# A change to a kernel

A Trainium2 kernel in raw Bass. Each change is traced through the code before it is run; then its result is given, and at the end why.

## The inputs

From the reference program:

~~~python
kernel_name = 'mk_conv_preact_d2_conv_nchw16_35c695'
~~~

The reference program's inputs, by name, type and shape:

~~~text
x: float32 [8, 16, 512, 512]
L0_conv_w_fft_real: float32 [16, 16, 3, 3, 3]
L0_conv_w_fft_imag: float32 [16, 16, 3, 3, 3]
L0_conv_rot_w: float32 [3, 16]
L0_conv_rot_b: float32 [3]
L0_conv_bn_gamma: float32 [3]
L0_conv_bn_beta: float32 [3]
L1_conv_weight: float32 [16, 16, 3, 3]
~~~

## The kernel

This version passes the check below.

~~~python
from contextlib import ExitStack
import concourse.bass as bass
from concourse import mybir
F32 = mybir.dt.float32
F16 = mybir.dt.float16
BF16 = mybir.dt.bfloat16
ALU = mybir.AluOpType
ACT = mybir.ActivationFunctionType
AX = mybir.AxisListType
B, C, H, W = 8, 16, 512, 512
P = 128
NPIX = H * W
GROUP = 2
K3 = 27
PITCH = W // 2 + 1
TROWS = H // 4 + 1
FOUT = TROWS * PITCH
FIN = (TROWS + 1) * PITCH + 1
BANK = 512
CB = 2
CH = CB * BANK
NFULL = FOUT // CH
NCH = NFULL + 1
TAIL = FOUT - NFULL * CH
TWIN = FIN - NFULL * CH
ROWS_CH = 4
NS = 6
RING = NS * CH
NP = 3
STEPS = 2 * NCH
THIRD = NCH // NP
AHEAD = 6
LAG = 5
SUM_LAG = 7
PRIMED = 8
LEAD = 8
GN_EPS, BN_EPS = 1e-5, 1e-5
YS = 16.0
WS = 64.0
QS = 1.0 / (2 * YS) ** 2
PXP = NPIX // P
ACHUNK = 2048
NACH = PXP * C // ACHUNK
ASLOTS = 8
AROUND = 4
ABLK = ACHUNK // P
AS = 2.0 ** -8
_COLS = [("mask_g", 128), ("fold", 16), ("gm", 128), ("rep", 128), ("pair", 16), ("id16", 16),
         ("ones", 128), ("id0", 256), ("id1", 256), ("pmask", 2), ("row0", 1), ("rown", 1),
         ("u", 9), ("v", 9), ("cm", 4), ("sm", 3)]
COL = {}
_at = 0
for _n, _w in _COLS:
    COL[_n] = (_at, _at + _w)
    _at += _w
NCONST = _at
def conv_program(nc, x_pix, x_tiles, wf, rotw, small, w1band, consts, out):
    ctx = ExitStack()
    with ctx:
        def sb(name, shape, dt=F32):
            return ctx.enter_context(nc.sbuf_tensor(name, shape, dt))
        def sem(name):
            return ctx.enter_context(nc.semaphore(name))
        img = sb("img", [P, LEAD + FIN + 1])
        nat = sb("nat", [P, 2, RING + 2], F16)
        shf = sb("shf", [P, NS, 2, CH + 2], F16)
        wc = sb("wc", [P, 2, 2, 2, 2, 64], F16)
        cst = sb("cst", [P, NCONST])
        w32 = sb("w32", [P, 256])
        w132 = sb("w132", [P, 256])
        wtmp = sb("wtmp", [P, 256])
        stats = sb("stats", [P, (CB * NFULL + 1) * 6])
        gnp = sb("gnp", [P, 4, B])
        cur = sb("cur", [P, 2, 4])
        sm = sb("sm", [P, 32])
        smallp = sb("smallp", [P, 9])
        rw = sb("rw", [C, 3])
        wfs = sb("wfs", [2 * K3, 256])
        zc = sb("zc", [P, 320])
        zt = sb("zt", [2 * K3, 9 * B])
        zu_ = sb("zu", [2 * K3, 9 * B])
        zero = sb("zero", [P, 16], F16)
        zerof = sb("zerof", [P, PITCH])
        eps = sb("eps", [P, 1])
        ps = ctx.enter_context(nc.psum_tensor("ps", [P, 8, 512], F32))
        ahi = nat.rearrange("p f n -> p (f n)")[:, 0:AROUND * ABLK * (P + 2)].rearrange(
            "p (s k c) -> p s k c", s=AROUND, k=ABLK)
        alo = shf.rearrange("p q f n -> p (q f n)")[:, 0:AROUND * ACHUNK].bitcast(BF16).rearrange(
            "p (s k c) -> p s k c", s=AROUND, k=ABLK)
        taps = nc.dram_tensor("taps_scratch", [B, C, 5, 5, C], F32).ap()
        o = LEAD + AHEAD * CH
        apix = img[:, o:o + ASLOTS * ACHUNK].rearrange("p (s n) -> p s n", s=ASLOTS)
        o += ASLOTS * ACHUNK
        gmask = img[:, o:o + B * P].rearrange("p (b q) -> p b q", b=B)
        o += B * P
        colsum = img[:, o:o + B]
        o += B
        gcol = img[:, o:o + 1]
        o += 1
        gtmp = img[:, o:o + P]
        o += P
        gram = img[0:C, o:o + B * C].rearrange("p (b c) -> p b c", b=B)
        o += B * C
        tapsb = img[0:9 * B, o:o + 256]
        o += 256
        zpad = img[:, o:o + 400]
        def c(name, parts=P):
            a, z = COL[name]
            return cst[0:parts, a:z]
        const_in = sem("const_in")
        primed = sem("primed")
        a_in = [sem(f"a_in{s}") for s in range(ASLOTS)]
        a_gram = sem("a_gram")
        a_hi = sem("a_hi")
        a_lo = sem("a_lo")
        a_zero = sem("a_zero")
        a_part = sem("a_part")
        a_mask = sem("a_mask")
        zpe = sem("zpe")
        zve = sem("zve")
        zac = sem("zac")
        zdma = sem("zdma")
        dve_step = sem("dve_step")
        x_in = [sem(f"x_in{s}") for s in range(NS)]
        w_in = sem("w_in")
        cur_ready = sem("cur_ready")
        y_act = sem("y_act")
        img_wrapped = sem("img_wrapped")
        sums_done = sem("sums_done")
        upper_done = sem("upper_done")
        y_ready = sem("y_ready")
        hi_ready = sem("hi_ready")
        lo_ready = sem("lo_ready")
        shf_in = [sem(f"shf_in{s}") for s in range(NS)]
        w_ready = sem("w_ready")
        pe_done = sem("pe_done")
        evac_done = sem("evac_done")
        st_in = sem("st_in")
        st_pe = sem("st_pe")
        st_var = sem("st_var")
        st_std = sem("st_std")
        out_done = [sem(f"out_done{s}") for s in range(NP)]
        y_raw = sem("y_raw")
        lo_part = sem("lo_part")
        row_done = sem("row_done")
        col_done = sem("col_done")
        pool_step = sem("pool_step")
        passed = sem("passed")
        def hold(eng, signal, value):
            eng.wait_ge(signal, value)
            eng.sem_inc(passed, 1)
        block = ctx.enter_context(nc.Block())
        def step(b, layer, i, r):
            return b * STEPS + layer * NCH + i * NS + r
        def ring(layer, r):
            return (layer * NCH + r) % NS
        def rounds(b, layer, i, r):
            return b * (STEPS // NS) + i + (layer * NCH + r) // NS
        def shf_count(b, layer, i, r):
            s = ring(layer, r)
            each = [(2 if s < NS - 1 else 3) * 16, (1 if s < NS - 1 else 2) * 16]
            used = [len(range(s, NCH, NS)), len(range((s - NCH) % NS, NCH, NS))]
            before = b * (each[0] * used[0] + each[1] * used[1]) + (each[0] * used[0] if layer == 1 else 0)
            return before + each[layer] * (i + r // NS + 1)
        def x_count(b, i, r):
            return 16 * (b * (6 if r % NS < 3 else 5) + i + r // NS + 1)
        def by_act(r):
            return r % 3 == 2
        def width_of(n):
            return TAIL if n == NFULL else CH
        def next_of(b):
            return nc.s_assert_within(b + 1, 1, B - 1, skip_runtime_bounds_check_because="b < B - 1 here")
        def first_of(b):
            return nc.s_assert_within(b - 1, 0, B - 1, skip_runtime_bounds_check_because="b > 0 here")
        @block.sync
        def _(sp):
            for dst, src in ((cst[:, :], consts), (rw[:, :], rotw), (smallp[:, :], small),
                             (wfs[:, :], wf), (w132[:, :], w1band)):
                sp.dma_start(dst, src).then_inc(const_in, 16)
            with sp.Fori(0, B) as b:
                with sp.Fori(0, NACH // ASLOTS) as jj:
                    for s in range(ASLOTS):
                        k = b * NACH + jj * ASLOTS + s
                        hold(sp, a_lo, k + 1)
                        sp.dma_start(apix[:, s, :], x_pix[b, :, bass.ds((jj * ASLOTS + s) * ACHUNK, ACHUNK)]
                                     ).then_inc(a_in[s], 16)
            for n in range(AHEAD):
                sp.dma_start(img[:, LEAD + n * CH:LEAD + (n + 1) * CH], x_tiles[0, :, n * CH:(n + 1) * CH]
                             ).then_inc(x_in[n], 16)
            hold(sp, zve, Z_ZPAD)
            sp.dma_start(taps.rearrange("b c p q o -> (b c) (p q o)"), zpad).then_inc(zdma, 16)
            hold(sp, zdma, 16)
            hold(sp, zve, Z_TAPS)
            def taps_out(b):
                for p_ in range(3):
                    sp.dma_start(taps[b, :, 1 + p_, 1:4, :].rearrange("c q o -> q c o"),
                                 tapsb[9 * b + 3 * p_:9 * b + 3 * p_ + 3, :].rearrange("q (c o) -> q c o", c=C)
                                 ).then_inc(zdma, 16)
            def load_weights(b, parts):
                for half in range(2):
                    for r in range(2):
                        if 2 * half + r not in parts:
                            continue
                        for ci in range(2):
                            g = ((half * 2 + r) * 2 + ci) * C
                            for rows, m in (((r, 4), 0),) if half == 0 else (((2 + r, 2), 0), ((r, 2), 128)):
                                sp.dma_start(w32[g:g + C, m:m + 64 * rows[1]].rearrange("c (a m) -> c a m", m=64),
                                             taps[b, :, rows[0]:rows[0] + rows[1], ci:ci + 4, :].rearrange(
                                                 "c a q o -> c a (q o)")).then_inc(w_in, 16)
            taps_out(0)
            hold(sp, zdma, 16 * 4)
            load_weights(0, range(4))
            for b in range(1, B):
                taps_out(b)
            def load_x(b, i, r, width=CH):
                hold(sp, out_done[r % NP], 16 * (b * THIRD + i * 2 + r // NP + 1))
                n = i * NS + r
                sp.dma_start(img[:, bass.ds(LEAD + n * CH, width)], x_tiles[b, :, bass.ds(n * CH, width)]
                             ).then_inc(x_in[r % NS], 16)
            def make_shifted(b, layer, i, r, last=False):
                s = ring(layer, r)
                base, width = s * CH, (TAIL if last else CH) + 1
                hold(sp, lo_ready, step(b, layer, i, r) + (1 if last else 2))
                if layer == 0:
                    sp.dma_start(shf[64:128, s, :, 0:width], nat[64:128, :, base:base + width]).then_inc(shf_in[s], 16)
                cuts = [0, width] if s < NS - 1 else [0, min(CH - PITCH, width // 2 if last else CH), width]
                for a, z in zip(cuts[:-1], cuts[1:]):
                    src = (base + PITCH + a) % RING
                    sp.dma_start(shf[0:64, s, :, a:z], nat[0:64, :, src:src + z - a]).then_inc(shf_in[s], 16)
            def store(b, i, r, width=CH):
                hold(sp, evac_done, step(b, 1, i, r) + 1 + PRIMED)
                hold(sp, out_done[r % NP], 16 * (b * THIRD + i * 2 + r // NP + THIRD))
                n = i * NS + r
                sp.dma_start(out[b, :, bass.ds(n * CH, width)], img[:, bass.ds(LEAD + n * CH, width)]
                             ).then_inc(out_done[r % NP], 16)
            def store_late(b, k):
                n = NCH - LAG + k
                store(b, 0, n, width_of(n))
            with sp.Fori(0, B) as b:
                for n in range(NS):
                    with sp.If(b > 0):
                        if n < LAG:
                            store_late(first_of(b), n)
                    load_x(b, 0, n + AHEAD)
                    make_shifted(b, 0, 0, n)
                with sp.Fori(1, 4) as i:
                    for r in range(NS):
                        load_x(b, i, r + AHEAD)
                        make_shifted(b, 0, i, r)
                for n in range(24, NCH):
                    if n + AHEAD < NCH:
                        load_x(b, 0, n + AHEAD, CH if n + AHEAD < NFULL else TWIN)
                    make_shifted(b, 0, 0, n, last=(n == NFULL))
                for n in range(NS):
                    make_shifted(b, 1, 0, n)
                    if n < 4:
                        with sp.If(b < B - 1):
                            if n == 0:
                                hold(sp, w_ready, 2 * b + 2)
                                hold(sp, zdma, 16 * (1 + 3 * B))
                            load_weights(next_of(b), (n,))
                    if n >= LAG:
                        store(b, 0, n - LAG)
                with sp.Fori(1, 4) as i:
                    for r in range(NS):
                        make_shifted(b, 1, i, r)
                        if r >= LAG:
                            store(b, i, r - LAG)
                        else:
                            store(b, i - 1, r + NS - LAG)
                for n in range(24, NCH):
                    make_shifted(b, 1, 0, n, last=(n == NFULL))
                    store(b, 0, n - LAG)
                    if NFULL - AHEAD <= n < NFULL:
                        with sp.If(b < B - 1):
                            load_x(next_of(b), 0, n - NFULL + AHEAD)
            for k in range(LAG):
                store_late(B - 1, k)
            for r in range(NP):
                sp.wait_ge(out_done[r], 16 * (B + 1) * THIRD)
        @block.tensor
        def _(pe):
            pe.sem_inc(pe_done, NS)
            pe.sem_inc(a_gram, AROUND)
            pe.wait_ge(a_zero, 1)
            with pe.Fori(0, B // 2) as bb:
                for h in range(2):
                    b = bb * 2 + h
                    accs = [ps[:, 2 * part + h, 0:P + 1] for part in range(2)]
                    pe.wait_ge(a_mask, b + 1)
                    for acc in accs:
                        nc.tensor.matmul(acc, zerof[:, 0:P], zerof[:, 0:P + 1], start=True, stop=False)
                    with pe.Fori(0, NACH // ASLOTS) as jj:
                        for s in range(ASLOTS):
                            pe.wait_ge(a_lo, b * NACH + jj * ASLOTS + s + 1 + ASLOTS)
                            for q in range(ABLK):
                                rhs = ahi[:, s % AROUND, q, 0:P + 1]
                                nc.tensor.matmul(accs[0], ahi[:, s % AROUND, q, 0:P], rhs, start=False, stop=False)
                                mm = nc.tensor.matmul(accs[1], alo[:, s % AROUND, q, :], rhs, start=False, stop=False)
                            mm.then_inc(a_gram, 1)
                    for acc in accs:
                        mm = nc.tensor.matmul(acc, zerof[:, 0:P], zerof[:, 0:P + 1], start=False, stop=True)
                    mm.then_inc(zpe, 1)
            done = B
            def mm(out_, lhs, rhs, last=True):
                m = nc.tensor.matmul(out_, lhs, rhs, start=True, stop=True)
                if last:
                    m.then_inc(zpe, 1)
            pe.wait_ge(const_in, 16 * 5)
            pe.wait_ge(zve, Z_SUMS)
            for h in range(2):
                mm(ps[0:C, 2 + h, 0:512], c("fold"), gmask[:, 4 * h:4 * h + 4, :].rearrange("p b q -> p (b q)"), False)
            mm(ps[0:C, 4, 0:B], c("fold"), colsum)
            pe.wait_ge(zve, Z_MOM)
            mm(ps[0:C, 4, 16:32], c("pair", C), zc[0:C, 0:16])
            pe.wait_ge(zve, Z_WA)
            for b in range(B):
                mm(ps[0:C, 4, 64 + 3 * b:67 + 3 * b], gram[:, b, :], zc[0:C, 72 + 3 * b:75 + 3 * b], b == B - 1)
            pe.wait_ge(zve, Z_FORMS)
            mm(ps[:, 5, 0:72], c("ones", C), zc[0:C, 96:168], False)
            mm(ps[:, 5, 128:152], c("rep", C), zc[0:C, 40:64])
            pe.wait_ge(zve, Z_T)
            mm(ps[0:9 * B, 6, 0:256], zt[:, :], wfs[:, :])
            def chunk(b, layer, i, r, width=CH, last=False):
                t = step(b, layer, i, r)
                s = ring(layer, r)
                pe.wait_ge(lo_ready, t + (1 if last else 2))
                pe.wait_ge(evac_done, t + 1 - NP + PRIMED)
                pe.wait_ge(shf_in[s], shf_count(b, layer, i, r))
                if layer == 1:
                    pe.wait_ge(upper_done, b * NCH + i * NS + r + 1)
                for q in range((width + BANK - 1) // BANK):
                    w = min(BANK, width - q * BANK)
                    k = 0
                    for whl, xhl in ((0, 0), (1, 0), (0, 1)):
                        for dj in range(2):
                            for kind in range(2):
                                at_ = q * BANK + dj
                                tiles = shf[:, s, xhl, at_:at_ + w] if kind else \
                                    nat[:, xhl, s * CH + at_:s * CH + at_ + w]
                                done = nc.tensor.matmul(
                                    ps[64 * kind:64 * kind + 64, CB * (s % NP) + q, 0:w],
                                    wc[:, layer, whl, kind, dj, :], tiles, start=(k == 0), stop=(k == 5))
                            k += 1
                done.then_inc(pe_done, 1)
            with pe.Fori(0, B) as b:
                for layer in range(2):
                    if layer == 1:
                        pe.wait_ge(st_in, b + 1)
                        nc.tensor.matmul(ps[:, 6, 0:2], c("gm"), sm[:, 2:4], start=True, stop=True).then_inc(st_pe, 1)
                    hold(pe, w_ready, 2 * b + layer + 2)
                    with pe.Fori(0, 5) as i:
                        for r in range(NS):
                            chunk(b, layer, i, r)
                    for n in range(30, NCH):
                        chunk(b, layer, 0, n, width_of(n), last=(n == NFULL))
        @block.scalar
        def _(act):
            act.sem_inc(evac_done, PRIMED)
            with act.Fori(0, B) as b:
                with act.Fori(0, NACH // ASLOTS) as jj:
                    for s in range(ASLOTS):
                        act.wait_ge(a_in[s], 16 * (b * (NACH // ASLOTS) + jj + 1))
                        act.wait_ge(a_gram, b * NACH + jj * ASLOTS + s + 1)
                        nc.scalar.activation(ahi[:, s % AROUND, :, 0:P], apix[:, s, :].rearrange("p (k c) -> p k c", c=P),
                                             ACT.Identity, scale=AS).then_inc(a_hi, 1)
            act.wait_ge(zve, Z_VAR)
            nc.scalar.activation(zc[0:C, 64:72], zc[0:C, 32:40], ACT.Sqrt).then_inc(zac, 1)
            act.wait_ge(zve, Z_BNVAR)
            nc.scalar.activation(zc[:, 176:179], zc[:, 172:175], ACT.Sqrt).then_inc(zac, 1)
            act.wait_ge(zve, Z_ANGLE)
            nc.scalar.activation(zc[:, 232:240], zc[:, 224:232], ACT.Tanh).then_inc(zac, 1)
            act.wait_ge(zve, Z_COSARG)
            nc.scalar.activation(zc[:, 248:256], zc[:, 240:248], ACT.Sin).then_inc(zac, 1)
            act.wait_ge(zve, Z_PHASE)
            nc.scalar.activation(zc[:, 272:288], zc[:, 256:272], ACT.Sin).then_inc(zac, 1)
            def y0(b, i, r, width=CH):
                if by_act(r):
                    if type(i) is int and i == 0 and r == 2:
                        act.wait_ge(cur_ready, b + 1)
                    hold(act, x_in[r % NS], x_count(b, i, r))
                    chunk = img[:, bass.ds(LEAD + (i * NS + r) * CH, width)]
                    nc.scalar.activation(chunk, chunk, ACT.Identity, bias=cur[:, 0, 3:4], scale=cur[:, 0, 1:2]
                                         ).then_inc(y_act, 1)
            def round_hi(b, layer, i, r, width=CH):
                t = step(b, layer, i, r)
                s = ring(layer, r)
                act.wait_ge(y_ready, t + 1)
                hold(act, pe_done, t + 1)
                nc.scalar.activation(nat[:, 0, s * CH:s * CH + width],
                                     img[:, bass.ds(LEAD + (i * NS + r) * CH, width)], ACT.Identity
                                     ).then_inc(hi_ready, 1)
            def evacuate(b, layer, i, r, width=CH):
                hold(act, pe_done, step(b, layer, i, r) + 1 + NS)
                at_ = CB * (ring(layer, r) % NP)
                banks = ps[:, at_:at_ + CB, :].rearrange("p a b -> p (a b)")
                nc.scalar.activation(img[:, bass.ds(LEAD + (i * NS + r) * CH, width)], banks[:, 0:width],
                                     ACT.Identity, bias=cur[:, layer, 0:1], scale=1.0 / (YS * WS)
                                     ).then_inc(evac_done, 1)
            with act.Fori(0, B) as b:
                for layer in range(2):
                    for n in range(NS):
                        if layer == 0 and n == 0:
                            y0(b, 0, 2)
                        round_hi(b, layer, 0, n)
                        if n >= LAG:
                            evacuate(b, layer, 0, n - LAG)
                        elif layer == 0:
                            with act.If(b > 0):
                                evacuate(first_of(b), 1, 0, NCH - LAG + n, width_of(NCH - LAG + n))
                        if layer == 0 and n > 0:
                            y0(b, 0, n + 2)
                    with act.Fori(1, 5) as i:
                        for r in range(NS):
                            round_hi(b, layer, i, r)
                            if r >= LAG:
                                evacuate(b, layer, i, r - LAG)
                            else:
                                evacuate(b, layer, i - 1, r + NS - LAG)
                            if layer == 0:
                                y0(b, i, r + 2)
                    for n in range(30, NCH):
                        round_hi(b, layer, 0, n, TWIN if n == NFULL else CH)
                        evacuate(b, layer, 0, n - LAG)
                        if layer == 0 and n + 2 < NCH:
                            y0(b, 0, n + 2, TWIN if n + 2 == NFULL else CH)
                    if layer == 0:
                        for n in range(NCH - LAG, NCH):
                            evacuate(b, 0, 0, n, width_of(n))
                        act.wait_ge(st_var, b + 1)
                        nc.scalar.activation(sm[:, 8:9], sm[:, 6:7], ACT.Sqrt, bias=eps[:, 0:1], scale=-QS
                                             ).then_inc(st_std, 1)
            for n in range(NCH - LAG, NCH):
                evacuate(B - 1, 1, 0, n, width_of(n))
        @block.gpsimd
        def _(pool):
            G = nc.gpsimd
            img_rows = img[:, LEAD:LEAD + TROWS * PITCH].rearrange("p (r s) -> p r s", s=PITCH)
            early = (NFULL - 1) * CH // PITCH
            def wrap(b, k, a, z):
                G.tensor_tensor(z, a, z, ALU.add).then_inc(pool_step, 1)
                hold(pool, pool_step, 6 * b + 2 * k + 1)
                return G.tensor_copy(a, z)
            with pool.Fori(0, B) as b:
                for k, (lo, hi) in enumerate(((0, early), (early, TROWS))):
                    pool.wait_ge(sums_done, 2 * b + k + 1)
                    wrap(b, k, img_rows[:, lo:hi, 0], img_rows[:, lo:hi, PITCH - 1]).then_inc(pool_step, 1)
                pool.wait_ge(pool_step, 6 * b + 4)
                wrap(b, 2, img_rows[:, 0, :], img_rows[:, TROWS - 1, :]).then_inc(pool_step, 1)
                pool.wait_ge(pool_step, 6 * b + 6)
                pool.sem_inc(img_wrapped, 1)
        @block.vector
        def _(ve):
            V = nc.vector
            ve.sem_inc(a_lo, ASLOTS)
            ve.sem_inc(a_mask, 2)
            ve.sem_inc(w_ready, 1)
            for r in range(NP):
                ve.sem_inc(out_done[r], 16 * THIRD)
            V.memset(zero[:, :], 0.0)
            V.memset(ahi[:, :, :, P:P + 1], 1.0)
            V.memset(zerof[:, :], 0.0).then_inc(a_zero, 1)
            V.memset(img[:, 0:LEAD], 0.0).then_inc(dve_step, 1)
            V.memset(eps[:, :], GN_EPS * QS).then_inc(dve_step, 1)
            ve.wait_ge(const_in, 16 * 5)
            with ve.Fori(0, B // 2) as bb:
                for h in range(2):
                    b = bb * 2 + h
                    with ve.Fori(0, NACH // ASLOTS) as jj:
                        for s in range(ASLOTS):
                            ve.wait_ge(a_hi, b * NACH + jj * ASLOTS + s + 1)
                            V.scalar_tensor_tensor(alo[:, s % AROUND, :, :], apix[:, s, :].rearrange("p (k c) -> p k c", c=P),
                                                   AS, ahi[:, s % AROUND, :, 0:P], ALU.mult, ALU.subtract).then_inc(a_lo, 1)
                    ve.wait_ge(zpe, b + 1)
                    V.tensor_copy(gtmp, ps[:, h, 0:P]).then_inc(a_part, 1)
                    V.tensor_copy(gcol[:, 0:1], ps[:, h, P:P + 1]).then_inc(a_part, 1)
                    ve.wait_ge(a_part, 3 * b + 2)
                    V.scalar_tensor_tensor(gtmp, ps[:, 2 + h, 0:P], 2.0, gtmp, ALU.mult, ALU.add).then_inc(a_part, 1)
                    V.tensor_tensor(colsum[:, bass.ds(b, 1)], ps[:, 2 + h, P:P + 1], gcol[:, 0:1], ALU.add)
                    hold(ve, a_part, 3 * b + 3)
                    V.tensor_tensor(gmask[:, bass.ds(b, 1), :].rearrange("p b q -> p (b q)"), gtmp,
                                    c("mask_g"), ALU.mult).then_inc(a_mask, 1)
            count = [0]
            def link(ins):
                count[0] += 1
                ins.then_inc(zve, 1)
                ve.wait_ge(zve, count[0])
                return count[0]
            pe_steps = [B]
            act_steps = [0]
            def after_pe():
                pe_steps[0] += 1
                ve.wait_ge(zpe, pe_steps[0])
            def after_act():
                act_steps[0] += 1
                ve.wait_ge(zac, act_steps[0])
            def at(k, n):
                assert k == n, (k, n)
            link(V.memset(zpad, 0.0))
            ve.wait_ge(a_mask, B + 2)
            at(link(V.tensor_scalar(colsum, colsum, 1.0 / (AS * NPIX), None, ALU.mult)), Z_SUMS)
            after_pe()
            for hh in range(2):
                link(V.tensor_reduce(gram[:, 4 * hh:4 * hh + 4, :],
                                     ps[0:C, 2 + hh, :].rearrange("p (b k c) -> p b c k", b=4, k=8),
                                     AX.X, ALU.add))
            link(V.tensor_scalar(gram, gram, 1.0 / (AS * AS * NPIX), None, ALU.mult))
            link(V.tensor_copy(zc[0:C, 0:8], ps[0:C, 4, 0:8]))
            diag = wtmp[0:C, 0:B * C].rearrange("p (b c) -> p b c", b=B)
            link(V.tensor_tensor(diag, gram, c("id16", C).unsqueeze(1).to_broadcast([C, B, C]), ALU.mult))
            n = link(V.tensor_reduce(zc[0:C, 8:16], diag, AX.X, ALU.add))
            at(n, Z_MOM)
            after_pe()
            gmean, var, std, inv = zc[0:C, 40:48], zc[0:C, 32:40], zc[0:C, 64:72], zc[0:C, 16:24]
            tmp = zc[0:C, 24:32]
            link(V.tensor_copy(gmean, ps[0:C, 4, 16:24]))
            link(V.tensor_tensor(tmp, gmean, gmean, ALU.mult))
            link(V.tensor_tensor(var, ps[0:C, 4, 24:32], tmp, ALU.subtract))
            at(link(V.tensor_scalar(var, var, GN_EPS, None, ALU.add)), Z_VAR)
            def newton(inv, std, var, tmp):
                link(V.reciprocal(inv, std))
                link(V.tensor_tensor(tmp, inv, inv, ALU.mult))
                link(V.tensor_tensor(tmp, tmp, var, ALU.mult))
                link(V.tensor_scalar(tmp, tmp, -0.5, 1.5, ALU.mult, ALU.add))
                link(V.tensor_tensor(inv, inv, tmp, ALU.mult))
            after_act()
            newton(inv, std, var, tmp)
            link(V.tensor_scalar(zc[0:C, 48:56], inv, YS, None, ALU.mult))
            link(V.tensor_tensor(tmp, inv, var, ALU.mult))
            link(V.tensor_scalar(zc[0:C, 56:64], tmp, WS, None, ALU.mult))
            wa = zc[0:C, 72:96].rearrange("p (b o) -> p b o", o=3)
            for k in range(3):
                n = link(V.tensor_scalar(wa[:, :, k], inv, rw[:, k:k + 1], None, ALU.mult))
            at(n, Z_WA)
            forms = zc[0:C, 96:168].rearrange("p (f b o) -> p f b o", f=3, o=3)
            link(V.tensor_tensor(tmp, zc[0:C, 0:8], gmean, ALU.subtract))
            for k in range(3):
                link(V.tensor_tensor(forms[:, 1, :, k], wa[:, :, k], zc[0:C, 0:8], ALU.mult))
                link(V.tensor_tensor(forms[:, 2, :, k], wa[:, :, k], tmp, ALU.mult))
            after_pe()
            at(link(V.tensor_tensor(zc[0:C, 96:120], zc[0:C, 72:96], ps[0:C, 4, 64:88], ALU.mult)), Z_FORMS)
            after_pe()
            q = zc[:, 96:168]
            link(V.tensor_copy(q, ps[:, 5, 0:72]))
            link(V.tensor_copy(gnp[:, 0:3, :], ps[:, 5, 128:152].rearrange("p (f b) -> p f b", f=3)))
            link(V.scalar_tensor_tensor(gnp[:, 3, :], gnp[:, 0, :], -1.0, gnp[:, 1, :], ALU.mult, ALU.mult))
            qz, qm, qs = q[:, 0:24], q[:, 24:48], q[:, 48:72]
            def bo(a):
                return a.rearrange("p (b o) -> p b o", o=3)
            def ob(a):
                return a.rearrange("p (b o) -> p o b", o=3)
            link(V.tensor_tensor(qm, qm, qm, ALU.mult))
            link(V.tensor_tensor(qz, qz, qm, ALU.subtract))
            for k in range(3):
                link(V.tensor_scalar(bo(qs)[:, :, k], bo(qs)[:, :, k], smallp[:, k:k + 1], None, ALU.add))
            zm = zc[:, 168:171]
            link(V.tensor_reduce(zm, ob(qs), AX.X, ALU.add))
            link(V.tensor_scalar(zm, zm, 1.0 / B, None, ALU.mult))
            for k in range(3):
                link(V.tensor_scalar(bo(qs)[:, :, k], bo(qs)[:, :, k], zm[:, k:k + 1], None, ALU.subtract))
            link(V.tensor_tensor(qm, qs, qs, ALU.mult))
            link(V.tensor_tensor(qz, qz, qm, ALU.add))
            bv = zc[:, 172:175]
            link(V.tensor_reduce(bv, ob(qz), AX.X, ALU.add))
            at(link(V.tensor_scalar(bv, bv, 1.0 / B, BN_EPS, ALU.mult, ALU.add)), Z_BNVAR)
            after_act()
            bi = zc[:, 180:183]
            newton(bi, zc[:, 176:179], bv, zc[:, 184:187])
            link(V.tensor_tensor(bi, bi, smallp[:, 3:6], ALU.mult))
            for k in range(3):
                link(V.tensor_scalar(bo(qs)[:, :, k], bo(qs)[:, :, k], bi[:, k:k + 1], smallp[:, 6 + k:7 + k],
                                     ALU.mult, ALU.add))
            at(link(V.tensor_reduce(zc[:, 224:232], bo(qs), AX.X, ALU.add)), Z_ANGLE)
            after_act()
            pi = 3.141592653589793
            at(link(V.tensor_scalar(zc[:, 240:248], zc[:, 232:240], pi / 4, pi / 2, ALU.mult, ALU.add)), Z_COSARG)
            after_act()
            link(V.tensor_scalar(zc[:, 256:264], zc[:, 248:256], 2 * pi / 3, None, ALU.mult))
            at(link(V.tensor_scalar(zc[:, 264:272], zc[:, 248:256], -2 * pi / 3, pi / 2, ALU.mult, ALU.add)), Z_PHASE)
            after_act()
            s1, c1 = zc[:, 272:280], zc[:, 280:288]
            s2, c2, s3, c3 = zc[:, 192:200], zc[:, 200:208], zc[:, 208:216], zc[:, 216:224]
            t8 = zc[:, 288:296]
            link(V.tensor_tensor(s2, s1, c1, ALU.mult))
            link(V.tensor_scalar(s2, s2, 2.0, None, ALU.mult))
            link(V.tensor_tensor(c2, c1, c1, ALU.mult))
            link(V.tensor_scalar(c2, c2, 2.0, -1.0, ALU.mult, ALU.add))
            link(V.tensor_tensor(s3, s2, c1, ALU.mult))
            link(V.tensor_tensor(t8, c2, s1, ALU.mult))
            link(V.tensor_tensor(s3, s3, t8, ALU.add))
            link(V.tensor_tensor(c3, c2, c1, ALU.mult))
            link(V.tensor_tensor(t8, s2, s1, ALU.mult))
            link(V.tensor_tensor(c3, c3, t8, ALU.subtract))
            n2 = 2 * K3
            cf, sf = zc[0:n2, 96:104], zc[0:n2, 104:112]
            cm, smk = c("cm", n2), c("sm", n2)
            link(V.tensor_scalar(cf, c1[0:n2, :], cm[:, 1:2], cm[:, 0:1], ALU.mult, ALU.add))
            link(V.scalar_tensor_tensor(cf, c2[0:n2, :], cm[:, 2:3], cf, ALU.mult, ALU.add))
            link(V.scalar_tensor_tensor(cf, c3[0:n2, :], cm[:, 3:4], cf, ALU.mult, ALU.add))
            link(V.tensor_scalar(sf, s1[0:n2, :], smk[:, 0:1], None, ALU.mult))
            link(V.scalar_tensor_tensor(sf, s2[0:n2, :], smk[:, 1:2], sf, ALU.mult, ALU.add))
            link(V.scalar_tensor_tensor(sf, s3[0:n2, :], smk[:, 2:3], sf, ALU.mult, ALU.add))
            ztb, zu = zt.rearrange("p (b t) -> p b t", t=9), zu_.rearrange("p (b t) -> p b t", t=9)
            def by_image(a):
                return a.unsqueeze(2).to_broadcast([n2, B, 9])
            def by_tap(a):
                return a.unsqueeze(1).to_broadcast([n2, B, 9])
            link(V.tensor_tensor(ztb, by_image(cf), by_tap(c("u", n2)), ALU.mult))
            link(V.tensor_tensor(zu, by_image(sf), by_tap(c("v", n2)), ALU.mult))
            n = link(V.tensor_tensor(ztb, ztb, zu, ALU.add))
            at(n, Z_T)
            after_pe()
            at(link(V.tensor_copy(tapsb, ps[0:9 * B, 6, 0:256])), Z_TAPS)
            V.tensor_scalar(w132[:, :], w132[:, :], WS, None, ALU.mult).then_inc(dve_step, 1)
            PER_IMAGE = 3 + 1 + 2 + 3 + 1 + 3
            mark = [0]
            def chain(ins, b):
                mark[0] += 1
                ins.then_inc(dve_step, 1)
                ve.wait_ge(dve_step, b * PER_IMAGE + mark[0] + 3)
            def weights(b, layer, w):
                chain(V.scalar_tensor_tensor(wtmp[:, :], c("id0" if layer == 0 else "id1"), cur[:, layer, 2:3], w,
                                             ALU.mult, ALU.add), b)
                for kind in range(2):
                    src = wtmp[:, 128 * kind:128 * kind + 128].rearrange("p (a d m) -> p a d m", a=2, d=2)
                    hi, lo = [wc[:, layer, part, kind].rearrange("p d (a m) -> p a d m", a=2) for part in range(2)]
                    chain(V.tensor_copy(hi, src), b)
                    ins = V.tensor_tensor(lo, src, hi, ALU.subtract)
                ins.then_inc(w_ready, 1)
            def normalize(dst, src, layer):
                return V.tensor_scalar(dst, src, cur[:, layer, 0:1], cur[:, layer, 1:2], ALU.subtract, ALU.mult)
            def split_lo(b, layer, i, r, width=CH):
                s = ring(layer, r)
                ve.wait_ge(hi_ready, step(b, layer, i, r) + 1)
                lo = V.tensor_tensor(nat[:, 1, s * CH:s * CH + width],
                                     img[:, bass.ds(LEAD + (i * NS + r) * CH, width)],
                                     nat[:, 0, s * CH:s * CH + width], ALU.subtract)
                if s == 0:
                    lo.then_inc(lo_part, 1)
                    ve.wait_ge(lo_part, rounds(b, layer, i, r) + 1)
                    V.tensor_copy(nat[:, :, RING:RING + 1], nat[:, :, 0:1]).then_inc(lo_ready, 1)
                else:
                    lo.then_inc(lo_ready, 1)
            def y0(b, i, r, width=CH):
                if by_act(r):
                    return
                ve.wait_ge(x_in[r % NS], x_count(b, i, r))
                chunk = img[:, bass.ds(LEAD + (i * NS + r) * CH, width)]
                normalize(chunk, chunk, 0).then_inc(y_raw, 1)
            def zero_edge(b, i, r, last=False):
                n = i * NS + r
                rows = 3 if last else ROWS_CH
                if by_act(r):
                    ve.wait_ge(y_act, b * THIRD + i * 2 + r // 3 + 1)
                else:
                    ve.wait_ge(y_raw, 2 * (b * THIRD + i * 2 + r // 3) + r % 3 + 1)
                if type(n) is int and n == 0:
                    V.tensor_copy(img[:, LEAD + 1:LEAD + PITCH], zerof[:, 1:PITCH])
                if last:
                    V.tensor_copy(img[:, LEAD + FOUT + 1:LEAD + FOUT + PITCH], zerof[:, 1:PITCH])
                edge = img[:, bass.ds(LEAD + n * (ROWS_CH * PITCH), (rows - 1) * PITCH + 1)]
                V.tensor_copy(edge[:, 0:(rows - 1) * PITCH + 1:PITCH], zero[:, 0:rows]).then_inc(y_ready, 1)
            def mask_row(b, first):
                at_ = LEAD + (0 if first else FOUT - PITCH)
                V.tensor_scalar(img[:, at_:at_ + PITCH], img[:, at_:at_ + PITCH],
                                c("row0" if first else "rown"), None, ALU.mult).then_inc(row_done, 1)
                hold(ve, row_done, 2 * b + (1 if first else 2))
            def mask_columns(b, i, r, last=False):
                ve.wait_ge(evac_done, step(b, 0, i, r) + 1 + PRIMED)
                if last:
                    mask_row(b, False)
                rows = 2 if last else ROWS_CH
                pairs = img[:, bass.ds(LEAD - 1 + (i * NS + r) * (ROWS_CH * PITCH), rows * PITCH)].rearrange(
                    "p (k s) -> p k s", s=PITCH)[:, :, 0:2]
                V.tensor_tensor(pairs, pairs, c("pmask").unsqueeze(1).to_broadcast([P, rows, 2]),
                                ALU.mult).then_inc(col_done, 1)
            def sum_x1(b, i, r, width=CH):
                n = i * NS + r
                ve.wait_ge(col_done, b * NCH + n + 1)
                for k in range((width + BANK - 1) // BANK):
                    w = min(BANK, width - BANK * k)
                    ins = V.bn_stats(stats[:, bass.ds((n * CB + k) * 6, 6)],
                                     img[:, bass.ds(LEAD + n * CH + BANK * k, w)])
                return ins
            def y1(b, i, r, width=CH):
                chunk = img[:, bass.ds(LEAD + (i * NS + r) * CH, width)]
                normalize(chunk, chunk, 1).then_inc(y_ready, 1)
            def copy_upper(b, i, r, width=CH, last=False):
                s = ring(1, r)
                ve.wait_ge(lo_ready, step(b, 1, i, r) + (1 if last else 2))
                V.tensor_copy(shf[64:128, s, :, 0:width + 1], nat[64:128, :, s * CH:s * CH + width + 1]
                              ).then_inc(upper_done, 1)
            def step0(b, i, r, last=False):
                mask_columns(b, i, r - SUM_LAG)
                y0(b, i, r, TWIN if last else CH)
                sum_x1(b, i, r - SUM_LAG)
                zero_edge(b, i, r, last)
                split_lo(b, 0, i, r - 1)
            with ve.Fori(0, B) as b:
                mark[0] = 0
                V.tensor_copy(cur[:, 0, :], gnp[:, :, bass.ds(b, 1)].rearrange("p f b -> p (f b)")
                              ).then_inc(cur_ready, 1)
                ve.wait_ge(cur_ready, b + 1)
                for n in range(SUM_LAG):
                    y0(b, 0, n)
                    if n > 0:
                        split_lo(b, 0, 0, n - 1)
                    zero_edge(b, 0, n)
                    if n == 1:
                        ve.wait_ge(w_in, 16 * 12 * (b + 1))
                        weights(b, 0, w32[:, :])
                ve.wait_ge(evac_done, step(b, 0, 0, 0) + 1 + PRIMED)
                mask_row(b, True)
                with ve.Fori(0, 4) as i:
                    for r in range(SUM_LAG, SUM_LAG + NS):
                        step0(b, i, r)
                step0(b, 0, 31)
                step0(b, 0, 32, last=True)
                split_lo(b, 0, 0, NFULL, TWIN)
                for n in range(NCH - SUM_LAG, NFULL - 1):
                    mask_columns(b, 0, n)
                    ins = sum_x1(b, 0, n)
                ins.then_inc(sums_done, 1)
                mask_columns(b, 0, NFULL - 1)
                mask_columns(b, 0, NFULL, last=True)
                sum_x1(b, 0, NFULL - 1)
                sum_x1(b, 0, NFULL, TAIL).then_inc(sums_done, 1)
                hold(ve, sums_done, 2 * b + 2)
                chain(V.bn_aggr(sm[:, 2:4], stats[:, :]), b)
                V.scalar_tensor_tensor(sm[:, 3:4], sm[:, 2:3], sm[:, 2:3], sm[:, 3:4], ALU.mult, ALU.add
                                       ).then_inc(st_in, 1)
                mean, neg, var, q, inv, two_q = cur[:, 1, 0:1], sm[:, 6:7], sm[:, 7:8], sm[:, 8:9], sm[:, 9:10], sm[:, 10:11]
                ve.wait_ge(st_pe, b + 1)
                chain(V.tensor_copy(mean, ps[:, 6, 0:1]), b)
                V.scalar_tensor_tensor(neg, mean, mean, ps[:, 6, 1:2], ALU.mult, ALU.subtract).then_inc(st_var, 1)
                ve.wait_ge(st_var, b + 1)
                chain(V.tensor_scalar(var, neg, -QS, GN_EPS * QS, ALU.mult, ALU.add), b)
                ve.wait_ge(st_std, b + 1)
                chain(V.reciprocal(inv, q), b)
                chain(V.scalar_tensor_tensor(two_q, inv, var, q, ALU.mult, ALU.add), b)
                chain(V.reciprocal(cur[:, 1, 1:2], two_q), b)
                ve.wait_ge(img_wrapped, b + 1)
                y1(b, 0, 0)
                y1(b, 0, 1)
                split_lo(b, 1, 0, 0)
                split_lo(b, 1, 0, 1)
                chain(V.tensor_scalar(cur[:, 1, 2:3], two_q, YS * WS, None, ALU.mult), b)
                weights(b, 1, w132[:, :])
                y1(b, 0, 2)
                copy_upper(b, 0, 0)
                y1(b, 0, 3)
                per_image = mark[0]
                for n in range(2, NS):
                    split_lo(b, 1, 0, n)
                    y1(b, 0, n + 2)
                    copy_upper(b, 0, n - 1)
                with ve.Fori(1, 5) as i:
                    for r in range(NS):
                        split_lo(b, 1, i, r)
                        y1(b, i, r + 2)
                        copy_upper(b, i, r - 1)
                split_lo(b, 1, 0, 30)
                y1(b, 0, NFULL, TWIN)
                copy_upper(b, 0, 29)
                for n in (31, 32):
                    split_lo(b, 1, 0, n, TWIN if n == NFULL else CH)
                    copy_upper(b, 0, n - 1)
                copy_upper(b, 0, NFULL, TAIL, last=True)
            assert per_image == PER_IMAGE, (per_image, PER_IMAGE)
Z_ZPAD = 1
Z_SUMS = 2
Z_MOM = Z_SUMS + 4 + 2
Z_VAR = Z_MOM + 4
Z_WA = Z_VAR + 5 + 3 + 3
Z_FORMS = Z_WA + 1 + 6 + 1
Z_BNVAR = Z_FORMS + 3 + 2 + 3 + 2 + 3 + 2 + 2
Z_ANGLE = Z_BNVAR + 5 + 1 + 3 + 1
Z_COSARG = Z_ANGLE + 1
Z_PHASE = Z_COSARG + 2
Z_T = Z_PHASE + 10 + 6 + 3
Z_TAPS = Z_T + 1
def row_first(band):
    import numpy as np
    return np.ascontiguousarray(band.reshape(P, 2, 2, 2, 32).transpose(0, 1, 3, 2, 4)).reshape(P, 256)
def constants():
    import numpy as np
    k = np.zeros((P, NCONST), np.float32)
    def put(name, a):
        lo, hi = COL[name]
        a = np.asarray(a, np.float32)
        k[0:a.shape[0], lo:hi] = a.reshape(a.shape[0], hi - lo)
    p = np.arange(P)
    ch = p % C
    put("mask_g", (p[:, None] // C) == (p[None, :] // C))
    put("fold", ch[:, None] == np.arange(C)[None, :])
    put("gm", (ch[:, None] // GROUP == ch[None, :] // GROUP) * (FOUT / (GROUP * NPIX)))
    put("rep", np.arange(C)[:, None] == ch[None, :])
    c16 = np.arange(C)
    put("pair", (c16[:, None] // GROUP == c16[None, :] // GROUP) / GROUP)
    put("id16", np.eye(C))
    put("ones", np.ones((P, P)))
    half, r, ci = p // 64, p // 32 % 2, p // 16 % 2
    id0, id1 = np.zeros((P, 2, 2, 64)), np.zeros((P, 2, 2, 64))
    for kind in range(2):
        rows0 = 2 * (half if kind == 0 else 1 - half) + r
        rows1 = 2 * (half if kind == 0 else 1 - half) + 1 - r
        for dj in range(2):
            for m in range(64):
                a, e, o_ = m // 32, m // 16 % 2, m % 16
                id0[:, kind, dj, m] = (ch == o_) & (rows0 == 2 - a) & (2 * dj + ci == 2 - e)
                id1[:, kind, dj, m] = (ch == o_) & (rows1 == 1 + a) & (2 * dj + 1 - ci == 1 + e)
    put("id0", row_first(id0))
    put("id1", row_first(id1))
    put("pmask", np.stack([ci == 1, ci == 0], 1))
    put("row0", (half == 1) & (r == 0))
    put("rown", ~((half == 1) & (r == 0)))
    f = np.array([0, 1, -1])
    f1, f2, f3 = (a.ravel() for a in np.meshgrid(f, f, f, indexing="ij"))
    fs = f1 + f2 + f3
    pp, qq = np.meshgrid(np.arange(3), np.arange(3), indexing="ij")
    ang = 2 * np.pi / 3 * (f1[:, None] + f2[:, None] * pp.ravel() + f3[:, None] * qq.ravel())
    g = WS / K3
    put("u", np.concatenate([np.cos(ang), -np.sin(ang)]) * g)
    put("v", np.concatenate([np.sin(ang), np.cos(ang)]) * g)
    put("cm", np.tile(np.abs(fs)[:, None] == np.arange(4), (2, 1)))
    put("sm", np.tile((np.abs(fs)[:, None] == np.arange(1, 4)) * np.sign(fs)[:, None], (2, 1)))
    return k
def lay_out(x, wr, wi, rot_w, rot_b, gamma, beta, w1):
    import numpy as np
    x = np.asarray(x)
    x_pix = np.ascontiguousarray(x.reshape(B, C, P, PXP).transpose(0, 2, 3, 1)).reshape(B, P, PXP * C)
    t = np.zeros((B, P, FIN), np.float32)
    rows = np.zeros((B, 4, 2, C, TROWS + 1, PITCH), np.float32)
    rows[:, :, :, :, 1:TROWS, 1:] = x.reshape(B, C, H // 4, 4, W // 2, 2).transpose(0, 3, 5, 1, 2, 4)
    t[:, :, 0:FIN - 1] = rows.reshape(B, P, FIN - 1)
    wf = np.concatenate([np.asarray(a).reshape(C, C, K3).transpose(2, 1, 0).reshape(K3, C * C) for a in (wr, wi)])
    small = np.ascontiguousarray(np.broadcast_to(
        np.concatenate([np.asarray(rot_b), np.asarray(gamma), np.asarray(beta)])[None, :], (P, 9)))
    w1 = np.asarray(w1)
    band = np.zeros((2, 2, 2, C, 2, 2, 2, 2, C), np.float32)
    for half in range(2):
        for r in range(2):
            for ci in range(2):
                for kind in range(2):
                    row = 2 * (half if kind == 0 else 1 - half) + 1 - r
                    for dj in range(2):
                        col = 2 * dj + 1 - ci
                        for a in range(2):
                            for e in range(2):
                                if 0 <= row - a < 3 and 0 <= col - e < 3:
                                    band[half, r, ci, :, kind, dj, a, e, :] = w1[:, :, 2 - (row - a), 2 - (col - e)].T
    return {"x_pix": x_pix, "x_tiles": t, "wf": np.ascontiguousarray(wf),
            "rotw": np.ascontiguousarray(np.asarray(rot_w).T), "small": small, "w1band": row_first(band),
            "consts": constants()}
def kernel(x, L0_conv_w_fft_real, L0_conv_w_fft_imag, L0_conv_rot_w, L0_conv_rot_b, L0_conv_bn_gamma,
           L0_conv_bn_beta, L1_conv_weight):
    import numpy as np
    import concourse.bacc as bacc
    from concourse.bass_utils import run_bass_kernel_spmd
    arrays = lay_out(x, L0_conv_w_fft_real, L0_conv_w_fft_imag, L0_conv_rot_w, L0_conv_rot_b,
                     L0_conv_bn_gamma, L0_conv_bn_beta, L1_conv_weight)
    nc = bacc.Bacc("TRN2", target_bir_lowering=False, num_devices=1)
    args = [nc.dram_tensor(name, a.shape, F32, kind="ExternalInput").ap() for name, a in arrays.items()]
    out = nc.dram_tensor("out", (B, P, FOUT), F32, kind="ExternalOutput").ap()
    conv_program(nc, *args, out)
    got = run_bass_kernel_spmd(nc, [arrays], core_ids=[0]).results[0]["out"]
    got = got.reshape(B, 4, 2, C, TROWS, PITCH)[..., :PITCH - 1].transpose(0, 3, 4, 1, 5, 2)
    return np.ascontiguousarray(got.reshape(B, C, 4 * TROWS, W)[:, :, 2:2 + H, :])
~~~

## The check

Each version is built for the chip and then run in the instruction-level simulator with its race detector on. The run must end, and the outputs must be finite and agree with the reference within bounds. A version can fail by a data race, a semaphore race, a deadlock, NaN or inf, wrong values, a read of memory that it has not written, or a refusal by the build. The simulator fills memory that was never written with NaN and refuses most reads of bytes that still belong to an earlier tile.

## Change 1, to the kernel above

~~~diff
--- before.py
+++ after.py
@@ -79,6 +79,7 @@
         zc = sb("zc", [P, 320])
         zt = sb("zt", [2 * K3, 9 * B])
         zu_ = sb("zu", [2 * K3, 9 * B])
+        tapsb = sb("tapsb", [9 * B, 256])
         zero = sb("zero", [P, 16], F16)
         zerof = sb("zerof", [P, PITCH])
         eps = sb("eps", [P, 1])
@@ -101,8 +102,6 @@
         o += P
         gram = img[0:C, o:o + B * C].rearrange("p (b c) -> p b c", b=B)
         o += B * C
-        tapsb = img[0:9 * B, o:o + 256]
-        o += 256
         zpad = img[:, o:o + 400]
         def c(name, parts=P):
             a, z = COL[name]
@@ -120,6 +119,7 @@
         zve = sem("zve")
         zac = sem("zac")
         zdma = sem("zdma")
+        taps_rest = sem("taps_rest")
         dve_step = sem("dve_step")
         x_in = [sem(f"x_in{s}") for s in range(NS)]
         w_in = sem("w_in")
@@ -150,6 +150,11 @@
             eng.wait_ge(signal, value)
             eng.sem_inc(passed, 1)
         block = ctx.enter_context(nc.Block())
+        def taps_out(eng, b, signal):
+            for row in range(3):
+                eng.dma_start(taps[b, :, 1 + row, 1:4, :].rearrange("c q o -> q c o"),
+                              tapsb[9 * b + 3 * row:9 * b + 3 * row + 3, :].rearrange("q (c o) -> q c o", c=C)
+                              ).then_inc(signal, 16)
         def step(b, layer, i, r):
             return b * STEPS + layer * NCH + i * NS + r
         def ring(layer, r):
@@ -191,11 +196,6 @@
             sp.dma_start(taps.rearrange("b c p q o -> (b c) (p q o)"), zpad).then_inc(zdma, 16)
             hold(sp, zdma, 16)
             hold(sp, zve, Z_TAPS)
-            def taps_out(b):
-                for p_ in range(3):
-                    sp.dma_start(taps[b, :, 1 + p_, 1:4, :].rearrange("c q o -> q c o"),
-                                 tapsb[9 * b + 3 * p_:9 * b + 3 * p_ + 3, :].rearrange("q (c o) -> q c o", c=C)
-                                 ).then_inc(zdma, 16)
             def load_weights(b, parts):
                 for half in range(2):
                     for r in range(2):
@@ -207,11 +207,9 @@
                                 sp.dma_start(w32[g:g + C, m:m + 64 * rows[1]].rearrange("c (a m) -> c a m", m=64),
                                              taps[b, :, rows[0]:rows[0] + rows[1], ci:ci + 4, :].rearrange(
                                                  "c a q o -> c a (q o)")).then_inc(w_in, 16)
-            taps_out(0)
+            taps_out(sp, 0, zdma)
             hold(sp, zdma, 16 * 4)
             load_weights(0, range(4))
-            for b in range(1, B):
-                taps_out(b)
             def load_x(b, i, r, width=CH):
                 hold(sp, out_done[r % NP], 16 * (b * THIRD + i * 2 + r // NP + 1))
                 n = i * NS + r
@@ -238,11 +236,11 @@
                 store(b, 0, n, width_of(n))
             with sp.Fori(0, B) as b:
                 for n in range(NS):
-                    with sp.If(b > 0):
-                        if n < LAG:
+                    make_shifted(b, 0, 0, n)
+                    if n < LAG:
+                        with sp.If(b > 0):
                             store_late(first_of(b), n)
                     load_x(b, 0, n + AHEAD)
-                    make_shifted(b, 0, 0, n)
                 with sp.Fori(1, 4) as i:
                     for r in range(NS):
                         load_x(b, i, r + AHEAD)
@@ -257,23 +255,23 @@
                         with sp.If(b < B - 1):
                             if n == 0:
                                 hold(sp, w_ready, 2 * b + 2)
-                                hold(sp, zdma, 16 * (1 + 3 * B))
+                                hold(sp, taps_rest, 16 * 3 * (B - 1))
                             load_weights(next_of(b), (n,))
                     if n >= LAG:
                         store(b, 0, n - LAG)
-                with sp.Fori(1, 4) as i:
+                with sp.Fori(1, 3) as i:
                     for r in range(NS):
                         make_shifted(b, 1, i, r)
                         if r >= LAG:
                             store(b, i, r - LAG)
                         else:
                             store(b, i - 1, r + NS - LAG)
-                for n in range(24, NCH):
+                for n in range(18, NCH):
                     make_shifted(b, 1, 0, n, last=(n == NFULL))
                     store(b, 0, n - LAG)
-                    if NFULL - AHEAD <= n < NFULL:
+                    if n % 2 == 0 and n < 18 + 2 * AHEAD:
                         with sp.If(b < B - 1):
-                            load_x(next_of(b), 0, n - NFULL + AHEAD)
+                            load_x(next_of(b), 0, (n - 18) // 2)
             for k in range(LAG):
                 store_late(B - 1, k)
             for r in range(NP):
@@ -441,6 +439,10 @@
                 G.tensor_tensor(z, a, z, ALU.add).then_inc(pool_step, 1)
                 hold(pool, pool_step, 6 * b + 2 * k + 1)
                 return G.tensor_copy(a, z)
+            pool.wait_ge(zve, Z_TAPS)
+            pool.wait_ge(zdma, 16)
+            for b in range(1, B):
+                taps_out(pool, b, taps_rest)
             with pool.Fori(0, B) as b:
                 for k, (lo, hi) in enumerate(((0, early), (early, TROWS))):
                     pool.wait_ge(sums_done, 2 * b + k + 1)
@@ -610,7 +612,7 @@
             n = link(V.tensor_tensor(ztb, ztb, zu, ALU.add))
             at(n, Z_T)
             after_pe()
-            at(link(V.tensor_copy(tapsb, ps[0:9 * B, 6, 0:256])), Z_TAPS)
+            at(link(V.tensor_copy(tapsb[:, :], ps[0:9 * B, 6, 0:256])), Z_TAPS)
             V.tensor_scalar(w132[:, :], w132[:, :], WS, None, ALU.mult).then_inc(dve_step, 1)
             PER_IMAGE = 3 + 1 + 2 + 3 + 1 + 3
             mark = [0]
~~~

### Trace

1. The diff, hunk by hunk.
 - `tapsb` becomes its own SBUF tensor [72, 256] F32, and its 256-column slice of `img` goes, so `zpad` moves down.
 - A semaphore `taps_rest` is added.
 - `taps_out` becomes a shared helper taking engine, image and signal.
 - SP writes only image 0's taps; the loop over b = 1..7 goes.
 - In the head of an image, `make_shifted` now precedes `store_late` and `load_x`.
 - The `zdma` wait for `16 * (1 + 3 * B)` becomes a `taps_rest` wait for `16 * 3 * (B - 1)`.
 - The layer-1 loop is `Fori(1, 3)` with an unrolled tail from 18; next-image loads go at even n.
 - Pool waits for `zve` and `zdma`, then writes the taps of images 1..7.
 - The DVE copy writes `tapsb[:, :]`.

2. Constants: PITCH 257, TROWS 129, FOUT 33153, FIN 33411, NFULL 32, NCH 33, TAIL 385, TWIN 643, THIRD 11, STEPS 66.

3. Space. `img` takes 133680 bytes, `nat` 24584, `shf` 24624, `wc` 2048, `cst` 4404; everything else with the new 1024 bytes is under 10 KiB. The sum is about 199 KB, against about 208 KiB usable (212992) by the Trainium skill's SBUF page. It fits.

4. Moved `zpad`. With 8 + 6144 + 16384 + 1024 + 8 + 1 + 128 + 128, it starts at column 23825 and ends at 24225. Neighbours `gram` and `gtmp` end at or before 23825. It is set by the first `link`, and SP holds `zve` at Z_ZPAD before reading it and `zdma` at 16 afterwards. Chunk 23's later load therefore overwrites bytes already read.

5. Who writes `tapsb` before it is read? Only `V.tensor_copy(tapsb[:, :], ps[0:9 * B, 6, 0:256])`, shape 72 x 256 on both sides, after `after_pe()`. Its link is Z_TAPS, the last `zve` count. SP holds Z_TAPS, and Pool has `pool.wait_ge(zve, Z_TAPS)`. Nothing writes `tapsb` again, and no image load now lands on it.

6. Pool's DMAs. Could they meet the zero fill of `taps`? `pool.wait_ge(zdma, 16)` covers that if the first 16 counts belong to the fill alone. SP issues the fill, holds `zdma` 16, and only then issues `taps_out(sp, 0, zdma)`. So no partial count of image 0's three DMAs can stand in for the fill. `zdma` ends at 16 + 48 = 64, which is the `16 * 4` hold.

 Pool writes `taps[1..7]`; SP writes and reads `taps[0]` meanwhile: disjoint DRAM. Each DMA is a plain F32 SBUF-to-DRAM copy of 3 partitions with 16-element runs, legal on the GpSimd queue, with few descriptors. The pattern's partition step is in dim 0 alone.

7. `taps_rest`: 7 images times 3 DMAs times 16 = 336, and the wait is 16 * 3 * 7 = 336. The Trainium skill's DMA page says only the full count means that all data has landed; this wait is the full total of every DMA on it. It stands before image 1's `load_weights`, in the branch at n = 0; later images find it already met. Pool issues the DMAs before its image loop and needs nothing from that loop, so SP cannot be stuck there. The `w32` overwrite still follows `hold(sp, w_ready, 2 * b + 2)`, and `w_in` still gains 12 * 16 per image.

8. Head of an image, reordered. Does `make_shifted` for chunk n wait for something SP issues later?
 - n = 0: `lo_ready` for chunk 1. DVE reaches `split_lo(1)` at its n = 2, needing x chunks 0..2, already preloaded, and weights loaded in the previous image (or, for b = 0, before the loop).
 - On ACT, `round_hi(1)` follows the evacuation of the previous image's chunk 28. That needs PE step 28, whose shifted copies SP issued before leaving the previous image.
 - n = 4: chunk 5's split comes after `y0(6)`; chunk 6's load was issued at SP's n = 0.
 - n = 5: chunk 6's split sits in `step0` with r = 7. It needs `y0(7)` (loaded at n = 1) and the evacuation of chunk 0, which needs shifted copy 0, issued at n = 0.
 All are behind SP, so there is no cycle.

9. Does delaying `store_late` starve anything? Evacuations of 28..32 on ACT wait only for `pe_done`. PE chunk 32 needs `evac_done` through chunk 29, which ACT gives at its n = 1 after `round_hi(1)`; that one needs PE step 28 only. Nothing in the first chunks waits for those stores. Loads of chunks 28..32 come later and hold `out_done`. At b = 0 the `If` skips the stores, and `load_x(0, 0, 6)` waits for 16, met by DVE's primed 176.

10. Writing `shf` earlier in SP's order: could PE still be reading the slot? `make_shifted` waits for `lo_ready` at t + 2, so chunk t + 1 was rounded after `hold(act, pe_done, t + 2)`. With 6 primed counts, that means PE finished step t - 5, past the slot's former user t - 6. This guard does not depend on where the stores sit.

11. Layer-1 loop. `Fori(1, 3)` covers n = 6..17 and stores 1..12 (i = 2, r = 5 stores n = 12). The tail starts at n = 18 and stores 13; it ends at n = 32 and stores 27, leaving 28..32 to `store_late`. For n = 13 the flat index gives 13 // 3 = 4, and the loop form i = 2, r = 1 gives 4 + 0 as well, so the `out_done` counts agree.

12. Next-image loads. Even n from 18 to 28 give (n - 18) // 2 = 0..5: six chunks, as AHEAD asks. Suspicion: the load now overwrites `img` while image b's layer 1 still runs. Chunk k waits for `out_done[k % 3]` at 16 * ((b + 1) * 11 + k // 3 + 1). Priming and earlier images give 11 * (b + 1), so the remainder is exactly the store of image b's chunk k. At n = 18 chunk 0's store was issued long before; at n = 28 chunk 5's likewise.

 That store held `evac_done` for the layer-1 step, which follows PE, `lo_ready`, and so the rounding and subtraction that read chunk k. Evacuations write only their own 1024 columns. The column masks, `bn_stats` and Pool's wraps belong to the earlier layer and precede `img_wrapped`. No reader of chunks 0..5 remains.

13. `x_in`: could an early increment meet an old wait? Image b's last waits on each slot concern chunks 27..32 in layer 0. DVE's and ACT's passing of them precedes layer 1's `lo_ready`, for which SP has waited. For b + 1, r = 0, `x_count` gives 16 * (6(b + 1) + 1), and slot 0 receives six loads per image (0, 6, ..., 30). The counts close.

14. Last image: `sp.If(b < B - 1)` skips loads, and the five final stores and 16 * 9 * 11 waits are untouched.

15. Weighing: no fault was found. The riskiest new access is the earlier load of the next image into `img` chunks 0..5, closed by `hold(sp, out_done[r % NP], ...)`; next is Pool's write of `taps`, closed by the `zdma` and `taps_rest` waits. The forecast is a pass.

Verdict before the run: it passes the check (chance of passing: 90 in 100).

### Result

The version passed the check.

## Why change 1 passed

A near version failed with a data race:

~~~text
RaceCondition: Single-core race (core 0)
WRITE(img) without proper synchronization with prior op READ(img) that updates taps_rest to 16, but this WRITE only waited on taps_rest >= 0. Both are SDMA packets (numbered per (queue, engine) ring, over the whole run, in the order their producers registered them): prior is packets on SWDGE queue 0 (qPoolDynamic) engines 0,1,2 (#0 on engine 0); current is packets on HWDGE queue of SP (qSPDynamicHW) engines 0,1,2,3,4,5,6,7,8,9,10,11,12,13,14,15 (#208 on engine 0): different DMA queues, and nothing but a waited semaphore orders packets across queues. Remedy: wait the earlier DMA's semaphore bef [cut]
[cut]
~~~

From that version to this one:

~~~diff
--- before.py
+++ after.py
@@ -80,4 +80,5 @@
         zt = sb("zt", [2 * K3, 9 * B])
         zu_ = sb("zu", [2 * K3, 9 * B])
+        tapsb = sb("tapsb", [9 * B, 256])
         zero = sb("zero", [P, 16], F16)
         zerof = sb("zerof", [P, PITCH])
@@ -102,6 +103,4 @@
         gram = img[0:C, o:o + B * C].rearrange("p (b c) -> p b c", b=B)
         o += B * C
-        tapsb = img[0:9 * B, o:o + 256]
-        o += 256
         zpad = img[:, o:o + 400]
         def c(name, parts=P):
@@ -614,5 +613,5 @@
             at(n, Z_T)
             after_pe()
-            at(link(V.tensor_copy(tapsb, ps[0:9 * B, 6, 0:256])), Z_TAPS)
+            at(link(V.tensor_copy(tapsb[:, :], ps[0:9 * B, 6, 0:256])), Z_TAPS)
             V.tensor_scalar(w132[:, :], w132[:, :], WS, None, ALU.mult).then_inc(dve_step, 1)
             PER_IMAGE = 3 + 1 + 2 + 3 + 1 + 3
~~~

The risky place is Pool's late reading of `tapsb`. SP first tests `taps_rest` in layer 1 of image 0, after all 33 of that image's layer-0 chunk loads have been issued. `tapsb = sb("tapsb", [9 * B, 256])` gives those bytes their own tensor, so no `load_x` can land on them.

The near version kept `tapsb` in `img`, at columns 23825 to 24080. Chunk 23 is loaded into columns 23560 to 24583 and is the only chunk that overlaps. Its load holds only `out_done`, which is primed for image 0. The message names a READ(img) that brings `taps_rest` to 16, on qPoolDynamic, and a WRITE(img) on qSPDynamicHW that waited for `taps_rest >= 0`. The write is not named; by the columns it is chunk 23's load.

In the first kernel SP issued both the tap DMAs and the loads. Likely protection: before chunk 23's load SP passes waits that depend on later `shf_in` DMAs of the same queue, whose full counts follow the earlier reads on each engine. On two queues that chain is gone.

The rule, in the message and in the Trainium skill's DMA page: only a waited semaphore orders DMAs of different queues.

The trace in hindsight. The forecast was right. Step 5 decided it: "no image load now lands on it", with Pool's wait for Z_TAPS for the first write. Step 4 placed chunk 23 over the old columns but did not link that to Pool's unwaited read; the final weighing ranked another load as riskier.

Step 9 is false in "waits for 16": `load_x(0, 0, 6)` has r // NP = 2, so it waits for 16 * 3 = 48. The primed 176 still meets it.

The pass settles, for the check, the doubts over the reordered head of an image, the earlier next-image loads and the `taps_rest` total of 336. On a chip: not run.

To carry over. When DMAs that read a buffer move to another engine's queue, list every later write to those bytes and find the waited semaphore before it; here a separate tensor removes the overlap, while the `taps_rest` wait comes too late to protect the old place.
